# A change to a kernel

A Trainium2 kernel in raw Bass. Each change is traced through the code before it is run; then its result is given, and at the end why.

## The inputs

From the reference program:

~~~python
kernel_name = 'mk_flamingo_gated_d2_seqx_r8_4bec26'
~~~

The reference program's inputs, by name, type and shape:

~~~text
x: float32 [8, 128, 256]
ctx_2048: float32 [8, 128, 256]
g_xattn: float32 [2]
g_ffn: float32 [2]
L0_xattn_time_decay: float32 [256]
L0_xattn_time_first: float32 [256]
L0_ffn_w_gate: float32 [1024, 256]
L0_ffn_w_up: float32 [1024, 256]
L0_ffn_w_down: float32 [256, 1024]
L1_xattn_w: float32 [256]
L1_xattn_u: float32 [256]
L1_ffn_w_gate_up: float32 [1408, 256]
L1_ffn_w_down: float32 [256, 704]
~~~

## The kernel

This version passes the check below.

~~~python
import numpy as np
import concourse.bass as bass
from concourse import mybir
from contextlib import ExitStack
def flamingo_gated_kernel(nc, x_in, ctx_t, chan, eye, w0, w1_gu, w1_dn, scales, out):
    f32, f16, bf16 = mybir.dt.float32, mybir.dt.float16, mybir.dt.bfloat16
    ALU, ACT, AX = mybir.AluOpType, mybir.ActivationFunctionType, mybir.AxisListType
    B, T, C = x_in.shape
    NCH = C // 128
    TP = T + 1
    W2 = NCH * TP
    HID0 = w0.shape[2] // NCH
    NJ0 = HID0 // 128
    PH = w1_gu.shape[0]
    NJ1 = w1_gu.shape[2]
    HID1 = PH * NJ1
    HALF0, HALF1 = HID0 // 2, HID1 // 2
    ROUND = float(3 * 2 ** 22)
    MAGIC = ROUND + 0x6600
    OFF = -1536.0
    QMAX = 127.0
    LN_EPS = 1e-5
    RMS_EPS = 1e-6
    MIN0 = 1e-5
    MIN1 = 1e-8
    L = B
    ctx = ExitStack()
    with ctx:
        def sb(name, shape, dt=f32):
            return ctx.enter_context(nc.sbuf_tensor(name, shape, dt))
        def pb(name, shape, dt=f32):
            return ctx.enter_context(nc.psum_tensor(name, shape, dt))
        def sem(name):
            return ctx.enter_context(nc.semaphore(name))
        X = sb("X", [128, B, C])
        V = sb("V", [128, B, NCH, TP])
        CH = sb("CH", [128, 12])
        I32 = sb("I32", [128, 128])
        I16 = sb("I16", [128, 128], f16)
        ones = sb("ones", [128, 2 * T])
        minus_half = sb("minus_half", [128, 1])
        minus_one = sb("minus_one", [128, 1])
        magic = sb("magic", [128, 1])
        unround = sb("unround", [128, 1])
        W0 = sb("W0", [128, 3, NCH * HID0])
        W0q = sb("W0q", [128, 3, NCH * HID0], bf16)
        W1 = sb("W1", [PH, 2, NJ1, C])
        W1m = sb("W1m", [PH, 2, 2, C])
        W1q = sb("W1q", [128, NCH * 2, PH, NJ1], bf16)
        D1 = sb("D1", [128, NCH, HID1])
        D1m = sb("D1m", [128, NCH, HID1])
        D1q = sb("D1q", [PH, NJ1, C], bf16)
        S1 = sb("S1", [PH, 2 * NJ1])
        R1 = sb("R1", [PH, 2 * NJ1])
        SD = sb("SD", [128, NCH])
        RD = sb("RD", [128, NCH])
        S1b = sb("S1b", [128, 4, HALF1])
        SDb = sb("SDb", [128, C])
        wexp = sb("wexp", [128, NCH])
        dec = sb("dec", [128, 2, NCH])
        UAB = sb("UAB", [128, 2, 2, NCH])
        AB = sb("AB", [128, 2, 2, 2, NCH])
        DIA = sb("DIA", [128, 2, 2, 2, NCH, 128])
        gate = sb("gate", [128, 4])
        DEC = sb("DEC", [128, 2, 2, NCH, TP])
        wabs = sb("wabs", [128, 6])
        wsum = sb("wsum", [128, 3])
        wmean = sb("wmean", [128, 3])
        wscale = sb("wscale", [128, 3])
        wworth = sb("wworth", [128, 6])
        absdump = sb("absdump", [128, HID0])
        ST6 = sb("ST6", [128, 2, 6])
        MV = sb("MV", [128, 2, 2])
        VE = sb("VE", [128, 2, 1])
        RSTD = sb("RSTD", [128, 2, 1])
        K = sb("K", [128, 2, C])
        EG = sb("EG", [128, 2, 2, NCH * TP])
        SC = sb("SC", [128, 2, 2, NCH * TP])
        LN = sb("LN", [128, 2, C])
        R0 = sb("R0", [128, 2, C])
        NR = sb("NR", [128, 2, 2, C])
        Y = sb("Y", [128, 2, C])
        FST6 = sb("FST6", [128, 2, 6])
        FMV = sb("FMV", [128, 2, 2])
        XC = sb("XC", [128, 2, C])
        AX1 = sb("AX1", [128, 2, 1])
        RX1 = sb("RX1", [128, 2, 1])
        QS1 = sb("QS1", [128, 2, 1])
        P1 = sb("P1", [128, 2, 8])
        P2 = sb("P2", [128, 2, 8])
        QX = sb("QX", [128, 2, C])
        XQ = sb("XQ", [128, 2, C], bf16)
        GS = sb("GS", [128, 2, HALF1])
        US = sb("US", [128, 2, HALF1])
        SIL = sb("SIL", [128, 2, HALF0])
        H = sb("H", [128, 2, HID0])
        SQ = sb("SQ", [128, HID0])
        SS = sb("SS", [128, 2, 1])
        AX2 = sb("AX2", [128, 2, 1])
        RX2 = sb("RX2", [128, 2, 1])
        QS2 = sb("QS2", [128, 2, 1])
        HM = sb("HM", [128, 2, HID0])
        HQ = sb("HQ", [128, 2, NJ0, 128], bf16)
        OS = sb("OS", [128, 2, C])
        pP = [pb(f"pP{h}", [128, 2, 512]) for h in range(2)]
        pT = pb("pT", [128, 512])
        pO = pb("pO", [128, 512])
        pH = pb("pH", [128, NJ0, 128], f16)
        pW = pb("pW", [128, 2, C])
        pT16 = pT[:, :].bitcast(f16)
        pK = [pT, pP[1][:, 1, :]]
        pND = [pP[0][:, 1, :].rearrange("p (k c) -> p k c", k=2), pW]
        pB = [pP[h][:, 0, :].bitcast(f16) for h in range(2)]
        pD = [pH[:, :, :].rearrange("p j n -> p (j n)"), pO[:, :].bitcast(f16)]
        s_chan, s_eye, s_x0, s_xr, s_v, s_vr, s_w1, s_d1, s_out = map(sem, (
            "chan_loaded", "eye_loaded", "x_first_loaded", "x_rest_loaded", "v_first_loaded", "v_rest_loaded",
            "w1_loaded", "d1_loaded", "out_stored"))
        s_w0 = [sem(f"w0_loaded_{name}") for name in ("gate", "up", "down")]
        s_pads, s_cst, s_ones, s_u, s_wexp, s_d, s_dec, s_gate, s_ab, s_gab, s_dia, s_i16, s_magic = map(sem, (
            "pads_set", "pool_constants", "ones_set", "u_split", "w_exp", "decay_exp", "decay_tiles", "gates_tanh",
            "ab_exp", "ab_gated", "ab_diagonals", "eye16_ready", "magic_set"))
        s_abs, s_wsum, s_wtot, s_wmean, s_wscale, s_wworth, s_wA, s_w0q = map(sem, (
            "w0_abs", "w0_partial", "w0_total", "w0_mean", "w0_scale", "w0_worth", "w0_rounded",
            "w0_ternary"))
        s_wB = sem("w0_down_rounded")
        s_amx, s_scl, s_rcp, s_sout, s_sin = map(sem, (
            "w1_rowmax", "w1_rowscale", "w1_recip", "scales_stored", "scales_loaded"))
        s_w1m, s_w1t, s_w1q, s_d1m, s_d1t, s_d1q = map(sem, (
            "w1_rounded", "w1_transposed", "w1_quantised", "d1_rounded", "d1_transposed", "d1_quantised"))
        s_bn, s_mv, s_ve, s_rstd, s_k, s_kT, s_exp, s_ev, s_scan, s_nd, s_ln, s_r0, s_nr, s_y = map(sem, (
            "bn_done", "meanvar_ready", "var_eps", "rstd_ready", "k_ready", "kT_ready", "exp_ready", "ev_ready",
            "scan_done", "numden_ready", "ln_den", "recip_guess", "newton_residue", "y_ready"))
        s_xw = [sem(f"x_updated_wkv{layer}") for layer in range(2)]
        s_xf = [sem(f"x_updated_ffn{layer}") for layer in range(2)]
        s_fbn, s_fmv, s_xc, s_ax1, s_rx1, s_qs1, s_qx, s_xT, s_xq, s_mm, s_gs, s_sil, s_us, s_h = map(sem, (
            "ffn_bn_done", "ffn_meanvar", "x_centred", "x_absmax", "x_recip_absmax", "x_quant_scale", "x_rounded",
            "x_transposed", "x_quantised", "gateup_ready", "gate_scaled", "silu_ready", "up_scaled", "h_ready"))
        s_ax2, s_rx2, s_qs2, s_sq, s_hma, s_hmb, s_hT, s_hq, s_dn, s_os = map(sem, (
            "h_absmax", "h_recip_absmax", "h_quant_scale", "h_sumsq", "h_rounded_act", "h_rounded_pool",
            "h_transposed", "h_quantised", "down_ready", "down_scaled"))
        s_var, s_rg, s_m1, s_unit, s_usq, s_ms, s_hr, s_rg2, s_m2, s_deq = map(sem, (
            "x_var_eps", "x_rstd_over_guard", "x_magnitude", "x_unit", "x_unit_squared", "h_mean_square", "h_rrms",
            "h_unit_over_guard", "h_magnitude", "down_unit"))
        s_pausev, s_pausep = sem("vector_pauses"), sem("pool_pauses")
        block = ctx.enter_context(nc.Block())
        EDGE = 3
        old, new = [(0, i) for i in range(EDGE)], [(1, i) for i in range(EDGE)]
        INTO_FFN = (old[0], old[1], new[0], old[2], new[1], new[2])
        INTO_WKV = (old[0], new[0], old[1], new[1], old[2], new[2])
        INTO_WKV_VECTOR = (old[0], new[0], new[1], old[1], new[2], old[2])
        def phases(eng, steps, into_wkv=INTO_WKV):
            for i in range(EDGE):
                steps[0](i, i)
            for k, step in enumerate(steps):
                step(EDGE, EDGE)
                with eng.Fori(EDGE + 1, L - 1, 2) as s:
                    step(s, 4)
                    step(s + 1, 5)
                if k + 1 < len(steps):
                    for is_new, i in (into_wkv if k == 1 else INTO_FFN):
                        steps[k + is_new](*((i, i) if is_new else (L + i, L + i)))
            for i in range(EDGE):
                steps[-1](L + i, L + i)
        def has(m, lag):
            return 0 <= m - lag < L
        @block.sync
        def _(sp):
            xv = x_in.rearrange("b t c -> t b c")
            sp.dma_start(CH[:, :], chan).then_inc(s_chan, 16)
            sp.dma_start(X[:, 0:2, :], xv[:, 0:2, :]).then_inc(s_x0, 16)
            sp.dma_start(I32[:, :], eye).then_inc(s_eye, 16)
            sp.dma_start(V[:, 0:2, :, :], ctx_t[:, 0:2, :, :]).then_inc(s_v, 16)
            sp.dma_start(X[:, 2:B, :], xv[:, 2:B, :]).then_inc(s_xr, 16)
            sp.dma_start(V[:, 2:B, :, :], ctx_t[:, 2:B, :, :]).then_inc(s_vr, 16)
            for w in range(3):
                sp.dma_start(W0[:, w, :], w0[:, w, :]).then_inc(s_w0[w], 16)
            sp.dma_start(W1[:, :, :, :], w1_gu).then_inc(s_w1, 16)
            sp.dma_start(D1[:, :, :], w1_dn).then_inc(s_d1, 16)
            ng = 2 * HID1
            sp.wait_ge(s_scl, 2)
            sp.dma_start(scales[0:ng].rearrange("(h p j) -> p h j", h=2, j=NJ1),
                         S1[:, :].rearrange("p (h j) -> p h j", h=2)).then_inc(s_sout, 16)
            sp.dma_start(scales[ng:ng + C].rearrange("(p c) -> p c", c=NCH), SD[:, :]).then_inc(s_sout, 16)
            sp.wait_ge(s_sout, 32)
            sp.dma_start(S1b[:, :, :].rearrange("p q n -> p (q n)"),
                         scales[None, 0:ng].to_broadcast([128, ng])).then_inc(s_sin, 16)
            sp.dma_start(SDb[:, :], scales[None, ng:ng + C].to_broadcast([128, C])).then_inc(s_sin, 16)
            for b in range(B):
                sp.wait_ge(s_xf[1], b + 1)
                sp.dma_start(out[b, :, :], X[:, b, :]).then_inc(s_out, 16)
            sp.wait_ge(s_out, 16 * B)
        @block.gpsimd
        def _(pool):
            g = nc.gpsimd
            g.memset(EG[:, :, :, :], 1.0).then_inc(s_pads, 1)
            g.memset(minus_half[:, :], -0.5)
            g.memset(minus_one[:, :], -1.0)
            g.memset(DEC[:, :, :, :, :], 0.0).then_inc(s_cst, 1)
            pool.wait_ge(s_cst, 1)
            def wkv(layer):
                def step(s, m):
                    if has(m, 0):
                        p, t = m % 2, s + layer * L
                        done = t + 1
                        pool.wait_ge(s_mv, done)
                        pool.sem_inc(s_pausep, 1)
                        g.tensor_scalar(VE[:, p, :], MV[:, p, 1:2], 1.0, LN_EPS, ALU.mult, ALU.add).then_inc(s_ve, 1)
                        pool.wait_ge(s_ve, done)
                        g.tensor_tensor(RSTD[:, p, :], VE[:, p, :], minus_half[:, :], ALU.pow).then_inc(s_rstd, 1)
                    if has(m, 1):
                        p, t = (m - 1) % 2, s - 1 + layer * L
                        if layer == 0 and m == 1:
                            pool.wait_ge(s_v, 16)
                        if layer == 0 and m == 3:
                            pool.wait_ge(s_vr, 16)
                        v = V[:, s - 1, :, :].rearrange("p c t -> p (c t)")
                        pool.wait_ge(s_exp, t + 1)
                        g.tensor_tensor(EG[:, p, 0, :], EG[:, p, 1, :], v, ALU.mult).then_inc(s_ev, 1)
                    if has(m, 3):
                        p, t = (m - 3) % 2, s - 3 + layer * L
                        pool.wait_ge(s_y, t + 1)
                        g.tensor_tensor(X[:, s - 3, :], X[:, s - 3, :], Y[:, p, :], ALU.add).then_inc(s_xw[layer], 1)
                return step
            def ffn(layer):
                G = MIN0 if layer == 0 else MIN1 * QMAX
                def down_unit(s, m):
                    if has(m, 2):
                        p, t = (m - 2) % 2, s - 2 + layer * L
                        q = P2[:, p, :]
                        rg2 = q[:, 2:3] if layer == 0 else P1[:, p, 6:7]
                        pool.wait_ge(s_ax2, t + 1)
                        if layer == 0:
                            pool.wait_ge(s_rg2, t + 1)
                        else:
                            pool.wait_ge(s_unit, t + 1)
                        pool.sem_inc(s_pausep, 1)
                        g.tensor_scalar(q[:, 3:4], AX2[:, p, :], rg2, 1.0, ALU.mult, ALU.max).then_inc(s_m2, 1)
                        pool.wait_ge(s_m2, t + 1)
                        g.tensor_tensor(q[:, 4:5], q[:, 3:4], wworth[:, 2 + layer:3 + layer], ALU.mult).then_inc(s_deq, 1)
                def step(s, m):
                    if layer == 0 and m == 0:
                        pool.wait_ge(s_wworth, 1)
                    if layer == 1:
                        down_unit(s, m)
                    if has(m, 0):
                        p, t = m % 2, s + layer * L
                        q = P1[:, p, :]
                        mul, add = (1.0 + RMS_EPS, RMS_EPS * LN_EPS) if layer == 0 else (1.0, LN_EPS)
                        pool.wait_ge(s_fmv, t + 1)
                        pool.sem_inc(s_pausep, 1)
                        g.tensor_scalar(q[:, 0:1], FMV[:, p, 1:2], mul * G * G, add * G * G, ALU.mult,
                                        ALU.add).then_inc(s_var, 1)
                        pool.wait_ge(s_var, t + 1)
                        g.tensor_tensor(q[:, 1:2], q[:, 0:1], minus_half[:, :], ALU.pow).then_inc(s_rg, 1)
                    if has(m, 2) and layer == 0:
                        p, t = (m - 2) % 2, s - 2
                        q = P2[:, p, :]
                        pool.wait_ge(s_sq, t + 1)
                        pool.wait_ge(s_usq, t + 1)
                        pool.sem_inc(s_pausep, 1)
                        g.tensor_scalar(q[:, 0:1], SS[:, p, :], P1[:, p, 7:8], RMS_EPS * G * G, ALU.mult,
                                        ALU.add).then_inc(s_ms, 1)
                        pool.wait_ge(s_ms, t + 1)
                        g.tensor_tensor(q[:, 1:2], q[:, 0:1], minus_half[:, :], ALU.pow).then_inc(s_hr, 1)
                        pool.wait_ge(s_hr, t + 1)
                        g.tensor_tensor(q[:, 2:3], q[:, 1:2], P1[:, p, 6:7], ALU.mult).then_inc(s_rg2, 1)
                    if has(m, 2) and layer == 0:
                        p, t = (m - 2) % 2, s - 2
                        pool.wait_ge(s_qs2, t + 1)
                        pool.sem_inc(s_pausep, 1)
                        g.tensor_scalar(HM[:, p, HALF0:HID0], H[:, p, HALF0:HID0], QS2[:, p, :], MAGIC, ALU.mult,
                                        ALU.add).then_inc(s_hmb, 1)
                    if has(m, 1) and layer == 1:
                        p, t = (m - 1) % 2, s - 1 + L
                        for h in range(2):
                            pool.wait_ge(s_sil, 2 * t + h + 1)
                            pool.wait_ge(s_us, 2 * (s - 1) + h + 1)
                            pool.wait_ge(s_hT, t - 1)
                            g.tensor_tensor(H[:, p, h * HALF1:(h + 1) * HALF1], SIL[:, h, 0:HALF1], US[:, h, :],
                                            ALU.mult).then_inc(s_h, 1)
                    if layer == 0:
                        down_unit(s, m)
                    if has(m, 0):
                        p, t = m % 2, s + layer * L
                        q = P1[:, p, :]
                        pool.wait_ge(s_ax1, t + 1)
                        pool.wait_ge(s_rg, t + 1)
                        pool.sem_inc(s_pausep, 1)
                        g.tensor_scalar(q[:, 2:3], AX1[:, p, :], q[:, 1:2], 1.0, ALU.mult, ALU.max).then_inc(s_m1, 1)
                        pool.wait_ge(s_m1, t + 1)
                        if layer == 0:
                            g.tensor_tensor(q[:, 5:6], q[:, 2:3], wworth[:, 0:1], ALU.mult)
                            g.tensor_tensor(q[:, 6:7], q[:, 2:3], wworth[:, 1:2], ALU.mult).then_inc(s_unit, 1)
                            pool.wait_ge(s_unit, t + 1)
                            pool.sem_inc(s_pausep, 1)
                            g.tensor_scalar(q[:, 7:8], q[:, 6:7], q[:, 6:7], G * G / HID0, ALU.mult, ALU.mult).then_inc(s_usq, 1)
                        else:
                            g.tensor_tensor(q[:, 5:6], q[:, 2:3], wworth[:, 4:5], ALU.mult)
                            g.tensor_tensor(q[:, 6:7], q[:, 2:3], wworth[:, 5:6], ALU.mult).then_inc(s_unit, 1)
                return step
            def with_weights(step):
                def both(s, m):
                    step(s, m)
                    if m == 0:
                        pool.wait_ge(s_wscale, 1)
                        pool.sem_inc(s_pausep, 1)
                        g.tensor_scalar(W0[:, 2, :], W0[:, 2, :], wscale[:, 2:3], ROUND, ALU.mult,
                                        ALU.add).then_inc(s_wB, 1)
                return both
            def with_d1(step):
                def both(s, m):
                    step(s, m)
                    if m == 2:
                        pool.wait_ge(s_rcp, 2)
                        pool.wait_ge(s_d1, 16)
                        for c in range(NCH):
                            g.tensor_scalar(D1m[:, c, :], D1[:, c, :], RD[:, c:c + 1], MAGIC, ALU.mult,
                                            ALU.add).then_inc(s_d1m, 1)
                return both
            phases(pool, [wkv(0), with_weights(ffn(0)), with_d1(wkv(1)), ffn(1)])
        @block.scalar
        def _(act):
            a = nc.scalar
            act.wait_ge(s_chan, 16)
            a.activation(wexp[:, :], CH[:, 0:2], ACT.Exp).then_inc(s_wexp, 1)
            act.wait_ge(s_wexp, 1)
            a.activation(dec[:, 0, :], wexp[:, :], ACT.Exp, scale=-1.0)
            a.activation(dec[:, 1, :], CH[:, 4:6], ACT.Exp).then_inc(s_d, 1)
            a.activation(gate[:, 0:2], CH[:, 8:10], ACT.Tanh, scale=-1.0)
            a.activation(gate[:, 2:4], CH[:, 10:12], ACT.Tanh).then_inc(s_gate, 1)
            act.wait_ge(s_u, 1)
            a.activation(AB[:, :, 0, :, :], UAB[:, :, :, :], ACT.Exp).then_inc(s_ab, 1)
            def diagonals(layer):
                act.wait_ge(s_gab, 1)
                act.wait_ge(s_eye, 16)
                for kind in range(2):
                    for term in range(2):
                        for c in range(NCH):
                            last = a.activation(DIA[:, layer, kind, term, c, :], I32[:, :], ACT.Copy,
                                                scale=AB[:, layer, kind, term, c:c + 1])
                last.then_inc(s_dia, 1)
            def wkv(layer, weights):
                def step(s, m):
                    if m == layer:
                        a.preload_act_table_set("natural_log_exp_and_others")
                    if layer == 0 and m in (0, 2):
                        diagonals(m // 2)
                    if m == 1:
                        act.wait_ge(s_pads, 1)
                    if has(m, 1):
                        p, t = (m - 1) % 2, s - 1 + layer * L
                        act.wait_ge(s_kT, t + 1)
                        a.activation(EG[:, p, 1, :].rearrange("p (c t) -> p c t", c=NCH)[:, :, 1:TP],
                                     pK[p][:, 0:C].rearrange("p (c t) -> p c t", c=NCH), ACT.Exp).then_inc(s_exp, 1)
                    weights(s, m)
                    if has(m, 2):
                        p, t = (m - 2) % 2, s - 2 + layer * L
                        act.wait_ge(s_nd, t + 1)
                        a.activation(LN[:, p, :], pND[p][:, 1, :], ACT.Ln).then_inc(s_ln, 1)
                        act.wait_ge(s_ln, t + 1)
                        a.activation(R0[:, p, :], LN[:, p, :], ACT.Exp, scale=-1.0).then_inc(s_r0, 1)
                return step
            def abs_piece(s, m):
                if 3 <= m < 9:
                    if m == 3:
                        act.wait_ge(s_w0[0], 16)
                    if m == 4:
                        act.wait_ge(s_w0[1], 16)
                    if m == 5:
                        act.wait_ge(s_w0[2], 16)
                    w = W0[:, :, :].rearrange("p m n -> p (m n)")
                    a.activation(absdump[:, :], w[:, bass.ds((s - 3) * HID0, HID0)], ACT.Abs,
                                 accum_out=wabs[:, bass.ds(s - 3, 1)]).then_inc(s_abs, 1)
            def w1_block(s, m):
                if has(m, 2):
                    p = (m - 2) % 2
                    act.wait_ge(s_w1t, s - 1)
                    src = pB[p][:, 0:4 * PH].rearrange("q (a n) -> q a n", a=4)
                    a.activation(W1q[:, :, :, bass.ds(s - 2, 1)].rearrange("q a n j -> q a (n j)"), src, ACT.Copy,
                                 bias=OFF).then_inc(s_w1q, 1)
                if has(m, 0):
                    p = m % 2
                    if m == 0:
                        act.wait_ge(s_rcp, 1)
                        act.wait_ge(s_magic, 1)
                    for h in range(2):
                        last = a.activation(W1m[:, p, h, :], W1[:, h, s, :], ACT.Identity,
                                            scale=R1[:, bass.ds(s + h * NJ1, 1)], bias=magic[0:PH, :])
                    last.then_inc(s_w1m, 1)
                if m == 3:
                    for c in range(NCH):
                        act.wait_ge(s_d1t, c + 1)
                        a.activation(D1q[:, :, c:C:NCH], pD[c][0:PH, :].rearrange("q (j n) -> q j n", j=NJ1),
                                     ACT.Copy, bias=OFF).then_inc(s_d1q, 1)
            def ffn(layer):
                half = HALF0 if layer == 0 else HALF1
                def silu(s, m, h):
                    if has(m, 1):
                        p, t = (m - 1) % 2, s - 1 + layer * L
                        act.wait_ge(s_unit, t + 1)
                        if layer == 0:
                            act.wait_ge(s_mm, 2 * t + h + 1)
                            src = pP[h][:, 0, 0:half]
                        else:
                            act.wait_ge(s_gs, 2 * (s - 1) + h + 1)
                            src = GS[:, h, :]
                        a.activation(SIL[:, h, 0:half], src, ACT.Silu, scale=P1[:, p, 5:6]).then_inc(s_sil, 1)
                def h_round(s, m):
                    if has(m, 2):
                        p, t = (m - 2) % 2, s - 2 + layer * L
                        n = HALF0 if layer == 0 else HID1
                        act.wait_ge(s_qs2, t + 1)
                        a.activation(HM[:, p, 0:n], H[:, p, 0:n], ACT.Copy, scale=QS2[:, p, :], bias=MAGIC).then_inc(s_hma, 1)
                def x_round(s, m):
                    if has(m, 0):
                        p, t = m % 2, s + layer * L
                        act.wait_ge(s_qs1, t + 1)
                        a.activation(QX[:, p, :], XC[:, p, :], ACT.Copy, scale=QS1[:, p, :], bias=MAGIC).then_inc(s_qx, 1)
                def h_evacuate(s, m):
                    if has(m, 2):
                        p, t = (m - 2) % 2, s - 2 + layer * L
                        k = 128 if layer == 0 else PH
                        act.wait_ge(s_hT, t + 1)
                        a.activation(HQ[0:k, p, :, :], pH[0:k, :, :], ACT.Copy, bias=OFF).then_inc(s_hq, 1)
                def h_squares(s, m):
                    if has(m, 1) and layer == 0:
                        p, t = (m - 1) % 2, s - 1
                        act.wait_ge(s_h, 2 * t + 2)
                        a.activation(SQ[:, :], H[:, p, :], ACT.Square, accum_out=SS[:, p, :]).then_inc(s_sq, 1)
                def step(s, m):
                    if layer == 1:
                        h_round(s, m)
                    silu(s, m, 0)
                    silu(s, m, 1)
                    if layer == 0:
                        h_round(s, m)
                    x_round(s, m)
                    if m == 0:
                        a.preload_act_table_set("silu_and_others")
                    h_evacuate(s, m)
                    h_squares(s, m)
                return step
            def w0_sign(w):
                if w < 2:
                    act.wait_ge(s_wA, w + 1)
                else:
                    act.wait_ge(s_wB, 1)
                a.activation(W0q[:, w, :], W0[:, w, :], ACT.Sign, bias=unround[:, :]).then_inc(s_w0q, 1)
            def with_signs(step, signs):
                def both(s, m):
                    step(s, m)
                    if m in signs:
                        w0_sign(signs[m])
                return both
            phases(act, [with_signs(wkv(0, abs_piece), {L: 0, L + 1: 1}), with_signs(ffn(0), {1: 2}), wkv(1, w1_block),
                         ffn(1)])
        @block.vector
        def _(dve):
            v = nc.vector
            v.memset(ones[:, :], 1.0).then_inc(s_ones, 1)
            v.memset(unround[:, :], -ROUND)
            v.memset(magic[:, :], MAGIC).then_inc(s_magic, 1)
            dve.wait_ge(s_chan, 16)
            u = CH[:, 0:8].rearrange("p (l k c) -> p l k c", l=2, k=2)[:, :, 1, :]
            v.tensor_scalar(UAB[:, :, 0, :], u, 0.0, -1.0, ALU.max, ALU.mult)
            v.tensor_scalar(UAB[:, :, 1, :], u, 0.0, None, ALU.min).then_inc(s_u, 1)
            def wkv(layer):
                def step(s, m):
                    if has(m, 1):
                        p, t = (m - 1) % 2, s - 1 + layer * L
                        dve.wait_ge(s_rstd, t + 1)
                        v.tensor_scalar(K[:, p, :], X[:, s - 1, :], MV[:, p, 0:1], RSTD[:, p, :], ALU.subtract,
                                        ALU.mult).then_inc(s_k, 1)
                    if has(m, 0):
                        p, t = m % 2, s + layer * L
                        if layer == 0:
                            if m == 0:
                                dve.wait_ge(s_x0, 16)
                            if m == 2:
                                dve.wait_ge(s_xr, 16)
                        else:
                            dve.wait_ge(s_xf[0], s + 1)
                        v.bn_stats(ST6[:, p, :], X[:, s, :]).then_inc(s_bn, 1)
                    if has(m, 2):
                        p, t = (m - 2) % 2, s - 2 + layer * L
                        dve.wait_ge(s_ev, t + 1)
                        if m == 2:
                            dve.wait_ge(s_dec, layer + 1)
                        v.tensor_tensor_scan(out=SC[:, p, :, :].rearrange("p k n -> p (k n)"),
                                             data0=DEC[:, layer, :, :, :].rearrange("p k c t -> p (k c t)"),
                                             data1=EG[:, p, :, :].rearrange("p k n -> p (k n)"),
                                             initial=0.0, op0=ALU.mult, op1=ALU.add).then_inc(s_scan, 1)
                    if has(m, 0):
                        p, t = m % 2, s + layer * L
                        dve.wait_ge(s_bn, t + 1)
                        dve.sem_inc(s_pausev, 1)
                        v.bn_aggr(MV[:, p, :], ST6[:, p, :]).then_inc(s_mv, 1)
                        if layer == 0 and m == 0:
                            consts()
                    if has(m, 3):
                        p, t = (m - 3) % 2, s - 3 + layer * L
                        dve.wait_ge(s_r0, t + 1)
                        v.tensor_tensor(NR[:, p, :, :], pND[p][:, :, :], R0[:, p, None, :].to_broadcast([128, 2, C]),
                                        ALU.mult).then_inc(s_nr, 1)
                    if has(m, 3):
                        p, t = (m - 3) % 2, s - 3 + layer * L
                        dve.wait_ge(s_nr, t + 1)
                        v.scalar_tensor_tensor(out=Y[:, p, :], in0=NR[:, p, 1, :], scalar=-2.0, in1=NR[:, p, 0, :],
                                               op0=ALU.add, op1=ALU.mult).then_inc(s_y, 1)
                    if layer == 0 and m in (1, 2):
                        multipliers(m - 1)
                return step
            def multipliers(layer):
                for c in range(NCH):
                    last = v.tensor_scalar(DEC[:, layer, :, c, 2:TP],
                                           ones[:, 0:2 * (TP - 2)].rearrange("p (k t) -> p k t", k=2),
                                           dec[:, layer, c:c + 1], None, ALU.mult)
                last.then_inc(s_dec, 1)
            def consts():
                dve.wait_ge(s_gate, 1)
                dve.wait_ge(s_ab, 1)
                for layer in range(2):
                    last = v.tensor_scalar(AB[:, layer, 1, :, :], AB[:, layer, 0, :, :], gate[:, layer:layer + 1],
                                           None, ALU.mult)
                last.then_inc(s_gab, 1)
                dve.wait_ge(s_ones, 1)
                dve.wait_ge(s_cst, 1)
                dve.wait_ge(s_d, 1)
                dve.wait_ge(s_eye, 16)
                v.tensor_copy(I16[:, :], I32[:, :]).then_inc(s_i16, 1)
            def w1_rowmax(h):
                if h == 0:
                    dve.wait_ge(s_w1, 16)
                v.tensor_reduce(S1[:, h * NJ1:(h + 1) * NJ1], W1[:, h, :, :], AX.X, ALU.max,
                                apply_absolute_value=True).then_inc(s_amx, 1)
            def ffn(layer):
                half = HALF0 if layer == 0 else HALF1
                def stats(s, m):
                    if has(m, 0):
                        p, t = m % 2, s + layer * L
                        dve.wait_ge(s_xw[layer], s + 1)
                        v.bn_stats(FST6[:, p, :], X[:, s, :]).then_inc(s_fbn, 1)
                def meanvar(s, m):
                    if has(m, 0):
                        p, t = m % 2, s + layer * L
                        dve.wait_ge(s_fbn, t + 1)
                        dve.sem_inc(s_pausev, 1)
                        v.bn_aggr(FMV[:, p, :], FST6[:, p, :]).then_inc(s_fmv, 1)
                def centre(s, m):
                    if has(m, 0):
                        p, t = m % 2, s + layer * L
                        dve.wait_ge(s_fmv, t + 1)
                        v.tensor_scalar(XC[:, p, :], X[:, s, :], FMV[:, p, 0:1], None, ALU.subtract).then_inc(s_xc, 1)
                def x_absmax(s, m):
                    if has(m, 0):
                        p, t = m % 2, s + layer * L
                        dve.wait_ge(s_xc, t + 1)
                        v.tensor_reduce(AX1[:, p, :], XC[:, p, :], AX.X, ALU.max,
                                        apply_absolute_value=True).then_inc(s_ax1, 1)
                def x_recip(s, m):
                    if has(m, 0):
                        p, t = m % 2, s + layer * L
                        dve.wait_ge(s_ax1, t + 1)
                        v.reciprocal(RX1[:, p, :], AX1[:, p, :]).then_inc(s_rx1, 1)
                def x_scale(s, m):
                    if has(m, 0):
                        p, t = m % 2, s + layer * L
                        dve.wait_ge(s_rg, t + 1)
                        dve.wait_ge(s_rx1, t + 1)
                        v.tensor_scalar(QS1[:, p, :], RX1[:, p, :], P1[:, p, 1:2], QMAX, ALU.min, ALU.mult).then_inc(s_qs1, 1)
                def x_evacuate(s, m):
                    if has(m, 1):
                        p, t = (m - 1) % 2, s - 1 + layer * L
                        dve.wait_ge(s_xT, t + 1)
                        v.tensor_scalar(XQ[:, p, :], pT16[:, 0:C], OFF, None, ALU.add).then_inc(s_xq, 1)
                def gate_scaled(s, m, h):
                    if has(m, 1):
                        p, t = (m - 1) % 2, s - 1 + L
                        if m == 1 and h == 0:
                            dve.wait_ge(s_sin, 32)
                        dve.wait_ge(s_mm, 2 * t + h + 1)
                        v.tensor_tensor(GS[:, h, :], pP[h][:, 0, 0:half], S1b[:, h, :], ALU.mult).then_inc(s_gs, 1)
                def up_scaled(s, m, h):
                    if has(m, 1):
                        v.tensor_tensor(US[:, h, :], pP[h][:, 1, 0:half], S1b[:, 2 + h, :], ALU.mult).then_inc(s_us, 1)
                def product(s, m, h):
                    if has(m, 1):
                        p, t = (m - 1) % 2, s - 1
                        if m >= 3:
                            dve.wait_ge(s_hT, t - 1)
                        dve.wait_ge(s_mm, 2 * t + h + 1)
                        dve.wait_ge(s_sil, 2 * t + h + 1)
                        v.tensor_tensor(H[:, p, h * half:(h + 1) * half], SIL[:, h, 0:half], pP[h][:, 1, 0:half],
                                        ALU.mult).then_inc(s_h, 1)
                def h_absmax(s, m):
                    if has(m, 2):
                        p, t = (m - 2) % 2, s - 2 + layer * L
                        dve.wait_ge(s_h, 2 * t + 2)
                        v.tensor_reduce(AX2[:, p, :], H[:, p, 0:2 * half], AX.X, ALU.max,
                                        apply_absolute_value=True).then_inc(s_ax2, 1)
                def h_recip(s, m):
                    if has(m, 2):
                        p, t = (m - 2) % 2, s - 2 + layer * L
                        dve.wait_ge(s_ax2, t + 1)
                        v.reciprocal(RX2[:, p, :], AX2[:, p, :]).then_inc(s_rx2, 1)
                def h_scale(s, m):
                    if has(m, 2):
                        p, t = (m - 2) % 2, s - 2 + layer * L
                        dve.wait_ge(s_rg2 if layer == 0 else s_unit, t + 1)
                        dve.wait_ge(s_rx2, t + 1)
                        rg2 = P2[:, p, 2:3] if layer == 0 else P1[:, p, 6:7]
                        v.tensor_scalar(QS2[:, p, :], RX2[:, p, :], rg2, QMAX, ALU.min, ALU.mult).then_inc(s_qs2, 1)
                def down_scaled(s, m):
                    if has(m, 3) and layer == 1:
                        p, t = (m - 3) % 2, s - 3 + L
                        dve.wait_ge(s_dn, t + 1)
                        v.tensor_tensor(OS[:, p, :], pO[:, 0:C], SDb[:, :], ALU.mult).then_inc(s_os, 1)
                def residual(s, m):
                    if has(m, 3):
                        p, t = (m - 3) % 2, s - 3 + layer * L
                        dve.wait_ge(s_deq, t + 1)
                        if layer == 0:
                            dve.wait_ge(s_dn, t + 1)
                        else:
                            dve.wait_ge(s_os, s - 3 + 1)
                        o = pO[:, 0:C] if layer == 0 else OS[:, p, :]
                        v.scalar_tensor_tensor(out=X[:, s - 3, :], in0=o, scalar=P2[:, p, 4:5], in1=X[:, s - 3, :],
                                               op0=ALU.mult, op1=ALU.add).then_inc(s_xf[layer], 1)
                def step(s, m):
                    stats(s, m)
                    x_evacuate(s, m)
                    meanvar(s, m)
                    h_absmax(s, m)
                    h_recip(s, m)
                    centre(s, m)
                    if layer == 0:
                        x_absmax(s, m)
                        if m in (1, 2):
                            w1_rowmax(m - 1)
                        product(s, m, 0)
                        h_scale(s, m)
                        x_recip(s, m)
                        x_scale(s, m)
                        product(s, m, 1)
                    else:
                        h_scale(s, m)
                        x_absmax(s, m)
                        gate_scaled(s, m, 0)
                        x_recip(s, m)
                        up_scaled(s, m, 0)
                        x_scale(s, m)
                        gate_scaled(s, m, 1)
                        up_scaled(s, m, 1)
                        down_scaled(s, m)
                    residual(s, m)
                return step
            def w1_scales():
                dve.wait_ge(s_amx, 2)
                v.tensor_scalar(S1[:, :], S1[:, :], 1.0 / QMAX, MIN1, ALU.mult, ALU.max).then_inc(s_scl, 1)
                dve.wait_ge(s_scl, 1)
                v.reciprocal(R1[:, :], S1[:, :]).then_inc(s_rcp, 1)
            def d1_scales():
                dve.wait_ge(s_d1, 16)
                v.tensor_reduce(SD[:, :], D1[:, :, :], AX.X, ALU.max, apply_absolute_value=True).then_inc(s_amx, 1)
                dve.wait_ge(s_amx, 3)
                v.tensor_scalar(SD[:, :], SD[:, :], 1.0 / QMAX, MIN1, ALU.mult, ALU.max).then_inc(s_scl, 1)
                dve.wait_ge(s_scl, 2)
                v.reciprocal(RD[:, :], SD[:, :]).then_inc(s_rcp, 1)
            def w0_sums():
                dve.wait_ge(s_abs, 6)
                pairs = wabs[:, :].rearrange("p (m a) -> p m a", a=2)
                v.tensor_tensor(wsum[:, :], pairs[:, :, 0], pairs[:, :, 1], ALU.add).then_inc(s_wsum, 1)
            def w0_means():
                dve.wait_ge(s_wtot, 1)
                v.tensor_scalar(wmean[:, :], pP[0][:, 0, 0:3], 1.0 / (HID0 * C), 1e-5, ALU.mult, ALU.max).then_inc(s_wmean, 1)
                dve.wait_ge(s_wmean, 1)
                v.reciprocal(wscale[:, :], wmean[:, :]).then_inc(s_wscale, 1)
                v.tensor_scalar(wworth[:, 0:2], wmean[:, 0:2], MIN0 / QMAX, None, ALU.mult)
                v.tensor_scalar(wworth[:, 2:3], wmean[:, 2:3], gate[:, 2:3], MIN0 / QMAX, ALU.mult, ALU.mult)
                v.tensor_scalar(wworth[:, 3:4], gate[:, 3:4], MIN1, None, ALU.mult)
                v.memset(wworth[:, 4:5], MIN1)
                v.memset(wworth[:, 5:6], 1.0 / QMAX).then_inc(s_wworth, 1)
                dve.wait_ge(s_wscale, 1)
            def w0_round(w):
                v.tensor_scalar(W0[:, w, :], W0[:, w, :], wscale[:, w:w + 1], ROUND, ALU.mult, ALU.add).then_inc(s_wA, 1)
            def with_w0(step):
                def both(s, m):
                    step(s, m)
                    if m == L:
                        w0_sums()
                    if m == L + 1:
                        w0_means()
                        w0_round(0)
                        w0_round(1)
                return both
            def with_scales(step):
                def both(s, m):
                    step(s, m)
                    if m == L:
                        w1_scales()
                    if m == L + 1:
                        d1_scales()
                return both
            phases(dve, [with_w0(wkv(0)), with_scales(ffn(0)), wkv(1), ffn(1)], INTO_WKV_VECTOR)
        @block.tensor
        def _(pe):
            n = nc.tensor
            pe.wait_ge(s_eye, 16)
            pe.wait_ge(s_i16, 1)
            def wkv(layer, weights):
                def step(s, m):
                    if has(m, 1):
                        p, t = (m - 1) % 2, s - 1 + layer * L
                        pe.wait_ge(s_k, t + 1)
                        for c in range(NCH):
                            last = n.transpose(pK[p][:, c * 128:(c + 1) * 128], K[:, p, c * 128:(c + 1) * 128], I32[:, :])
                        last.then_inc(s_kT, 1)
                    if has(m, 2):
                        p, t = (m - 2) % 2, s - 2 + layer * L
                        if m == 2:
                            pe.wait_ge(s_dia, layer + 1)
                        pe.wait_ge(s_scan, t + 1)
                        for kind in (1, 0):
                            for c in range(NCH):
                                o = pND[p][:, kind, c * 128:(c + 1) * 128]
                                n.matmul(o, SC[:, p, kind, c * TP:c * TP + T], DIA[:, layer, 1 - kind, 0, c, :],
                                         start=True, stop=False)
                                last = n.matmul(o, EG[:, p, kind, c * TP + 1:(c + 1) * TP],
                                                DIA[:, layer, 1 - kind, 1, c, :], start=False, stop=True)
                        last.then_inc(s_nd, 1)
                    weights(s, m)
                return step
            def w1_block(s, m):
                if has(m, 1):
                    p = (m - 1) % 2
                    if m >= 3:
                        pe.wait_ge(s_w1q, s - 2)
                    pe.wait_ge(s_w1m, s)
                    low = W1m[:, p, :, :].rearrange("p h c -> p (h c)").bitcast(f16)
                    for c in range(NCH):
                        for h in range(2):
                            o = (c * 2 + h) * PH
                            i = 2 * (h * C + c * 128)
                            last = n.transpose(pB[p][:, o:o + PH], low[:, i:i + 256:2], I16[0:PH, 0:PH])
                    last.then_inc(s_w1t, 1)
                if m == 3:
                    for c in range(NCH):
                        pe.wait_ge(s_d1m, c + 1)
                        low = D1m[:, c, :].bitcast(f16)
                        for j in range(NJ1):
                            last = n.transpose(pD[c][0:PH, j * 128:(j + 1) * 128], low[:, 2 * j * PH:2 * (j + 1) * PH:2],
                                               I16[:, :])
                        last.then_inc(s_d1t, 1)
            def ffn(layer):
                half = HALF0 if layer == 0 else HALF1
                nj, k = (NJ0, 128) if layer == 0 else (NJ1, PH)
                def weight(kind, c, h):
                    if layer == 0:
                        o = c * HID0 + h * half
                        return W0q[:, kind, o:o + half]
                    w = W1q[:, c * 2 + kind, :, :].rearrange("p n j -> p (n j)")
                    return w[:, h * half:(h + 1) * half]
                def down(j):
                    return W0q[:, 2, j * C:(j + 1) * C] if layer == 0 else D1q[:, j, :]
                def step(s, m):
                    if has(m, 1):
                        p, t = (m - 1) % 2, s - 1 + layer * L
                        if layer == 0 and m == 1:
                            pe.wait_ge(s_w0q, 2)
                            pe.wait_ge(s_wmean, 1)
                        if layer == 1 and m == 1:
                            pe.wait_ge(s_w1q, NJ1)
                            pe.wait_ge(s_d1q, NCH)
                        pe.wait_ge(s_xq, t + 1)
                        for h in range(2):
                            if m > 1:
                                pe.wait_ge(s_h, 2 * t + h - 1)
                            for kind in range(2):
                                for c in range(NCH):
                                    last = n.matmul(pP[h][:, kind, 0:half], XQ[:, p, c * 128:(c + 1) * 128],
                                                    weight(kind, c, h), start=c == 0, stop=c == NCH - 1)
                            last.then_inc(s_mm, 1)
                    if has(m, 3):
                        p, t = (m - 3) % 2, s - 3 + layer * L
                        pe.wait_ge(s_hq, t + 1)
                        if m > 3:
                            pe.wait_ge(s_xf[layer], s - 3)
                        if layer == 0 and m == 3:
                            pe.wait_ge(s_w0q, 3)
                        for j in range(nj):
                            last = n.matmul(pO[:, 0:C], HQ[0:k, p, j, :], down(j), start=j == 0, stop=j == nj - 1)
                        last.then_inc(s_dn, 1)
                    if has(m, 2):
                        p, t = (m - 2) % 2, s - 2 + layer * L
                        pe.wait_ge(s_hma, t + 1)
                        low = HM[:, p, :].bitcast(f16)
                        for j in range(nj):
                            if layer == 0 and j == nj // 2:
                                pe.wait_ge(s_hmb, t + 1)
                            last = n.transpose(pH[0:k, j, :], low[:, 2 * j * k:2 * (j + 1) * k:2], I16[:, :])
                        last.then_inc(s_hT, 1)
                    if has(m, 0):
                        p, t = m % 2, s + layer * L
                        pe.wait_ge(s_qx, t + 1)
                        low = QX[:, p, :].bitcast(f16)
                        for c in range(NCH):
                            last = n.transpose(pT16[:, c * 128:(c + 1) * 128], low[:, c * 256:(c + 1) * 256:2], I16[:, :])
                        last.then_inc(s_xT, 1)
                return step
            def w0_total(s, m):
                if m == L:
                    pe.wait_ge(s_wsum, 1)
                    n.matmul(pP[0][:, 0, 0:3], ones[:, 0:128], wsum[:, :], start=True, stop=True).then_inc(s_wtot, 1)
            phases(pe, [wkv(0, w0_total), ffn(0), wkv(1, w1_block), ffn(1)])
def kernel(**inputs):
    import concourse.bacc as bacc
    from concourse.bass_utils import run_bass_kernel_spmd
    a = {k: np.asarray(v) for k, v in inputs.items()}
    def chunks(v):
        return v.reshape(2, 128).T
    gates = np.concatenate([a["g_xattn"], a["g_ffn"]])
    hid0 = a["L0_ffn_w_gate"].shape[0]
    hid1 = a["L1_ffn_w_down"].shape[1]
    blocks1 = 8
    batch, tokens, width = a["x"].shape
    ctx = a["ctx_2048"].transpose(2, 0, 1).reshape(2, 128, batch, tokens).transpose(1, 2, 0, 3)
    data = {
        "x_in": a["x"],
        "ctx_t": np.concatenate([ctx[:, :, :, :1], ctx], axis=3),
        "chan": np.concatenate([chunks(a["L0_xattn_time_decay"]), chunks(a["L0_xattn_time_first"]),
                                chunks(a["L1_xattn_w"]), chunks(a["L1_xattn_u"]),
                                np.broadcast_to(gates, (128, 4))], axis=1),
        "eye": np.eye(128, dtype=np.float32),
        "w0": np.stack([a["L0_ffn_w_gate"].T.reshape(2, 128, hid0).transpose(1, 0, 2).reshape(128, -1),
                        a["L0_ffn_w_up"].T.reshape(2, 128, hid0).transpose(1, 0, 2).reshape(128, -1),
                        a["L0_ffn_w_down"].T.reshape(hid0 // 128, 128, 256).transpose(1, 0, 2).reshape(128, -1)], axis=1),
        "w1_gu": a["L1_ffn_w_gate_up"].reshape(2, hid1 // blocks1, blocks1, 256).transpose(1, 0, 2, 3),
        "w1_dn": a["L1_ffn_w_down"].reshape(128, 2, hid1),
    }
    data = {k: np.ascontiguousarray(v) for k, v in data.items()}
    nc = bacc.Bacc("TRN2", target_bir_lowering=False, num_devices=1)
    args = [nc.dram_tensor(k, v.shape, mybir.dt.from_np(v.dtype), kind="ExternalInput").ap() for k, v in data.items()]
    out = nc.dram_tensor("out", a["x"].shape, mybir.dt.float32, kind="ExternalOutput").ap()
    scales = nc.dram_tensor("scales", (2 * hid1 + width,), mybir.dt.float32, kind="Internal").ap()
    flamingo_gated_kernel(nc, *args, scales, out)
    r = run_bass_kernel_spmd(nc, [data], core_ids=[0])
    return r.results[0]["out"]
~~~

## The check

Each version is built for the chip and then run in the instruction-level simulator with its race detector on. The run must end, and the outputs must be finite and agree with the reference within bounds. A version can fail by a data race, a semaphore race, a deadlock, NaN or inf, wrong values, a read of memory that it has not written, or a refusal by the build. The simulator fills memory that was never written with NaN and refuses most reads of bytes that still belong to an earlier tile. The race detector takes semaphore waits and drains, with what follows from them, as order. Queue order serves between TensorE's matmuls and transposes, except in the row-tile case below; on another engine it does not order a compute instruction's write after an earlier compute instruction's read, whatever the distance. It also counts as data races, when nothing orders them, two engines on one PSUM bank and 32-partition quadrant, reads included; two matmuls from different row tiles of one tiling mode into one bank and quadrant; and two Pool instructions in which different Q7 cores both read or both write the same 16 partitions, the cores being counted from each operand's start partition. A wait on an engine's compute instruction covers its earlier compute instructions. Most reads of SBUF or PSUM bytes last written under another tensor's name are refused, padding included.

## Change 1, to the kernel above

~~~diff
--- before.py
+++ after.py
@@ -343,8 +343,8 @@
                 def step(s, m):
                     if m == layer:
                         a.preload_act_table_set("natural_log_exp_and_others")
-                    if layer == 0 and m in (0, 2):
-                        diagonals(m // 2)
+                    if layer == 0 and m == 0:
+                        diagonals(0)
                     if m == 1:
                         act.wait_ge(s_pads, 1)
                     if has(m, 1):
~~~

### Trace

1. The diff has one hunk, in `wkv(layer, weights).step` on the Activation queue. `if layer == 0 and m in (0, 2): diagonals(m // 2)` becomes `if layer == 0 and m == 0: diagonals(0)`. It touches the `DIA[:, layer, ...]` writes, the reads of `I32` and `AB`, the waits on `s_gab` and `s_eye`, and the increment of `s_dia`. No shape, address, bank or semaphore declaration changes.

2. What the old lines issued: `phases` first runs `steps[0](i, i)` for i = 0, 1, 2, so `wkv(0)` sees m = 0, 1, 2. At m = 0 came `diagonals(0)` and at m = 2 `diagonals(1)`. Each call writes 2 kinds x 2 terms x 2 chunks = 8 blocks of [128, 128] and ends with `last.then_inc(s_dia, 1)`. The old total on `s_dia` was 2. The new total is 1, with only `DIA[:, 0, ...]` written.

3. Could another place supply the second increment or write? `s_dia` appears in the semaphore map, in `diagonals`, and in the tensor queue's wait. `DIA` is written only in `diagonals`. The third phase, `wkv(1, w1_block)`, has layer = 1, so the guard `layer == 0` blocks the call there. In phase 0 the loop trips carry m = 4 or 5 and the tail m = L, L+1, L+2, none of which is 0. So `s_dia` stays at 1.

4. Layer 0 consumer: at m = 2 the tensor queue runs `pe.wait_ge(s_dia, layer + 1)` with layer = 0, that is `s_dia >= 1`. The eighth activation of `diagonals(0)` raises it to 1, and the wait covers the seven earlier activations. Matmuls read `DIA[:, 0, 1 - kind, 0 or 1, c, :]`, all written. Layer 0 is intact.

5. Do the removed waits matter to anything else on Activation? `diagonals(1)` waited on `s_gab >= 1` and `s_eye >= 16`, both already met on the same queue inside `diagonals(0)`. Later activations have their own waits: `s_kT`, `s_nd`, `s_w0`, `s_magic`. `EG` in row 1 is still preceded by `act.wait_ge(s_pads, 1)` at m = 1. No ordering was carried by the second call alone. `AB[:, 1, ...]` is now written and unread, which does no harm.

6. Layer 1 consumer: the third entry in the tensor queue's list is `wkv(1, w1_block)`, reached with m = 0, 1, 2 through `INTO_WKV` while `ffn(0)` drains. The last item is `new[2]`, giving step(2, 2). There `has(m, 2)` is 0 <= 0 < L, so the block runs, p = 0, t = L, and `if m == 2: pe.wait_ge(s_dia, layer + 1)` asks for `s_dia >= 2`. The value is 1 and no instruction remains that would raise it.

7. Can the tensor queue get that far? `ffn(0)`'s items wait on `s_xq`, `s_h`, `s_hq`, `s_xf[0]`, `s_hma`, `s_hmb`, the m = 1 and m = 2 items of `wkv(1)` on `s_k`, and the m = 1 item also on `s_w1m`. None of them depends on the second diagonals, and none needs an `s_nd` count above L. With `old[2]` before it, the tensor queue has issued all its `ffn(0)` work. So the queue arrives at the wait and stays.

8. Is `DIA[:, 1, ...]` read before the wait? The layer 1 matmuls with `DIA[:, layer, 1 - kind, 0, c, :]` follow that wait on the same queue. The never-written bytes therefore are not read; the NaN fill or an unwritten-read refusal is not met.

9. Who is held with it: `s_nd` stops at L. Activation at `wkv(1)` m = 2 waits `act.wait_ge(s_nd, t + 1)` = L + 1, for ever. The vector queue then waits on `s_r0 >= L + 1` at m = 3, Pool on `s_y`, and the sync queue on `s_xf[1] >= 1` before the first store to `out`. The run never ends.

10. Other faults weighed: the shortened Activation stream makes no access unordered, since every cross-engine access keeps its own wait, and no wait on `s_dia` is met by alternative increments. Space and operand legality are untouched. The forecast is a hang, certain on every schedule, at the tensor queue's `s_dia >= 2`; it comes before any read of the unwritten layer 1 diagonals.

Verdict before the run: it deadlocks (chance of passing: 1 in 100).

### Result

The version deadlocked.

~~~text
DeadlockException: Deadlock detected!
simulate(): machine quiescent with 19 timeline(s) still parked — deadlock:
  core 0 I-1602: parked on SemWait { wait: SyncWait { sync_type: semaphore, id: 156, ant_name: Some("recip_guess"), wait_mode: sem_ge_imm, wait_value: Some(9), wait_reg: None }, receive_overhead_ns: 7 }
  core 0 I-2293: parked on SemWait { wait: SyncWait { sync_type: semaphore, id: 122, ant_name: Some("ab_diagonals"), wait_mode: sem_ge_imm, wait_value: Some(2), wait_reg: None }, receive_overhead_ns: 12 }
  core 0 I-428: parked on SemWait { wait: SyncWait { sync_type: semaphore, id: 151, ant_name: Some("exp_ready"), wait_mode: sem_ge_imm, wait_value: Some(11), wait_reg: None }, receive_overhead_ns: 35 }
  core 0 I-70: parked on SemWait { wait: SyncWait { sync_type: semaphore, id: 162, ant_name: Some("x_updated_ffn1"), wait_mode: sem_ge_imm, wait_value: Some(1), wait_reg: None }, receive_overhead_ns: 0 }
  core 0 I-937: parked on SemWait { wait: SyncWait { sync_type: semaphore, id: 154, ant_name: Some("numden_ready"), wait_mode: sem_ge_imm, wait_value: Some(9), wait_reg: None }, receive_overhead_ns: 8 }
[cut]
~~~

## Trying a fix

Step 6 of the trace found it: I-2293, parked on "ab_diagonals" at 2, is the tensor queue's `pe.wait_ge(s_dia, layer + 1)` with layer 1. The repair must supply `diagonals(1)` before that wait; `wkv(1)` at m = 0 does so without restoring the layer 0 call.

~~~diff
--- before.py
+++ after.py
@@ -344,6 +344,6 @@
                     if m == layer:
                         a.preload_act_table_set("natural_log_exp_and_others")
-                    if layer == 0 and m == 0:
-                        diagonals(0)
+                    if m == 0:
+                        diagonals(layer)
                     if m == 1:
                         act.wait_ge(s_pads, 1)
~~~

Each layer now issues its own eight blocks once, at m = 0, so `s_dia` reaches 2 and `DIA[:, 1, ...]` is written before the tensor queue's m = 2 reads. The second call's waits on `s_gab` and `s_eye` are already met, so no cycle arises. Its Copy activations run beside `ffn(0)`'s own Copy ones, before the layer 1 table preload; that small risk weighs little. Chance of passing: 96 in 100.

The patched version passed the check.

The run confirms that the hang is gone and no other fault shows; the patched version was not run on a chip. The patch cures the fault: it writes the layer 1 blocks that the matmuls read and raises `s_dia` to 2, and the two waits that the second call brings, on `s_gab` and `s_eye`, are already met on that queue. It keeps the change's removal of the call at m = 2 of `wkv(0)`. By the code, `wkv(1)` at m = 1 would also do, still ahead of the first layer 1 `s_nd` wait.

## Why change 1 failed

A wait passes only when the increments add up to its threshold. The rule comes from the code: `last.then_inc(s_dia, 1)` adds 1 per call of `diagonals`, and the tensor queue's threshold is `layer + 1`. Before the change, `m in (0, 2)` made one call for each layer, so both thresholds were met.

A chip would hang too (not run): the Trainium skill's "Debugging Trainium Hangs" names unsatisfiable semaphore waits as a usual cause.

The trace in hindsight. The forecast of a hang was right. Steps 3 and 6 decided it. Step 9 is false in one place: "Pool on `s_y`". At m = 3 of `wkv(1)` Pool first reaches `pool.wait_ge(s_exp, t + 1)` with t = 3 - 1 + 8 = 10, so 11. Activation had raised `s_exp` to 10 at m = 2 before stopping at `s_nd` 9, so Pool never gets to the `s_y` wait, as the printed `exp_ready` 11 shows. Its Activation, Vector and sync waits match the message.

Step 5 is also false in a detail: `AB[:, 1, ...]` is not wholly unread, because the Vector queue's `consts` still reads `AB[:, 1, 0, ...]` to write `AB[:, 1, 1, ...]`. Only the reads in `diagonals(1)` are gone, and the verdict does not change. The failing run settles step 7's question whether the tensor queue gets to the wait.

To carry over. When a change removes an instruction that raises a semaphore, recount the remaining increments against every wait on that semaphore, in later phases as well. Where the removed code also wrote data that a later reader needs, a repair must supply the writes along with the count.
